# A change to a kernel

A Trainium2 kernel in raw Bass. Each change is traced through the code before it is run; then its result is given, and at the end why.

## The inputs

The reference program's inputs, by name, type and shape:

~~~text
dense_ctx: float32 [1024, 16]
ids: int32 [1024, 32]
tbl_0: float32 [125000, 32]
tbl_1: float32 [125000, 32]
tbl_2: float32 [125000, 32]
tbl_3: float32 [1250, 32]
tbl_4: float32 [1000, 32]
tbl_5: float32 [1000, 32]
tbl_6: float32 [1250, 32]
tbl_7: float32 [12500, 32]
tbl_8: float32 [1250, 32]
tbl_9: float32 [125000, 32]
tbl_10: float32 [1000, 32]
tbl_11: float32 [125000, 32]
tbl_12: float32 [1000, 32]
tbl_13: float32 [12500, 32]
tbl_14: float32 [1250, 32]
tbl_15: float32 [12500, 32]
tbl_16: float32 [12500, 32]
tbl_17: float32 [1250, 32]
tbl_18: float32 [1250, 32]
tbl_19: float32 [125000, 32]
tbl_20: float32 [125000, 32]
tbl_21: float32 [12500, 32]
tbl_22: float32 [12500, 32]
tbl_23: float32 [1250, 32]
tbl_24: float32 [1000, 32]
tbl_25: float32 [1000, 32]
tbl_26: float32 [12500, 32]
tbl_27: float32 [1250, 32]
tbl_28: float32 [1250, 32]
tbl_29: float32 [1000, 32]
tbl_30: float32 [1000, 32]
tbl_31: float32 [1250, 32]
W_top1: float32 [272, 512]
b_top1: float32 [512]
W_top2: float32 [512, 256]
b_top2: float32 [256]
W_top3: float32 [256, 1]
L0_rec_filter_0: float32 [1, 1024, 128]
L0_rec_filter_1: float32 [1, 4096, 128]
~~~

## The kernel

This version passes the check below. Parts that the changes do not touch are left out, as marked.

~~~python
from contextlib import ExitStack
import concourse.bass as bass
from concourse import mybir
F32 = mybir.dt.float32
F32R = mybir.dt.float32r
BF16 = mybir.dt.bfloat16
I32 = mybir.dt.int32
U32 = mybir.dt.uint32
ALU = mybir.AluOpType
ACT = mybir.ActivationFunctionType
AX = mybir.AxisListType
P = 128
FIELDS = 32
DIM = 32
BATCH = 1024
N1 = 128
N2 = 128
COLS = 512
B_TILE = COLS // DIM
TILES = BATCH // B_TILE
BLOCKS = BATCH // P
T_BLOCK = TILES // BLOCKS
PARTS = 3
XROWS = PARTS * FIELDS
H_CHUNK = 8
M_CHUNK = P // H_CHUNK
FORMS = FIELDS // H_CHUNK
TURNS = N1 // M_CHUNK
MG = TURNS // 2
GROUPS = 2 * FORMS
GCOLS = MG * COLS
S_CHUNK = P // FIELDS
SHIFTS = FIELDS // 2 // S_CHUNK
HALF = FIELDS // 2
KINDS = "PFPPPPFV"
LEAD = {"P": 5, "V": 5, "F": 1}
FULL = [g for g in range(GROUPS) if KINDS[g] == "F"]
SPLIT = [g for g in range(GROUPS) if KINDS[g] != "F"]
ON_POOL = [g for g in range(GROUPS) if KINDS[g] == "P"]
ON_DVE = [g for g in range(GROUPS) if KINDS[g] == "V"]
Z_RING = 3
HI_RING = 4
LO_RING = 3
POOL_CUTS = 1
MAKES = [sorted(((s + LEAD[KINDS[g]]) // GROUPS, g) for g in range(GROUPS)
                if (s + LEAD[KINDS[g]]) % GROUPS == g) for s in range(GROUPS)]
L1_AT = (3, 7)
ORDER = [made for step in MAKES for made in step]
AHEAD_OF = {g: ahead for ahead, g in ORDER}
FIRST = [g for ahead, g in ORDER if ahead]
LAST = [g for ahead, g in ORDER if not ahead]
MADE = FIRST + LAST
PAIRS = [MADE[2 * f:2 * f + 2] for f in range(FORMS)]
FORM_OF = [MADE.index(g) // 2 for g in range(GROUPS)]
HALF_OF = [MADE.index(g) % 2 for g in range(GROUPS)]
FORMS_AT = {0: (0, 2), 1: (0, 3), 2: (1, 0), 6: (1, 1)}
SELECTORS = FORMS + 1 + SHIFTS + 1
# ... lines 58 to 61 left out
CTX = 16
def ring_slot(parity, g, size):
    return (len(SPLIT) * parity + SPLIT.index(g)) % size
def slot_before(parity, g, size):
    at = len(SPLIT) * parity + SPLIT.index(g)
    back = next(n for n in range(1, 2 * len(SPLIT) + 1) if (at - n) % (2 * len(SPLIT)) % size == at % size)
    r = SPLIT.index(g) - back
    return -(r // len(SPLIT)), SPLIT[r % len(SPLIT)]
LAST_IN = sorted((max(g for g in SPLIT if ring_slot((TILES - 1) % 2, g, Z_RING) == n), n) for n in range(Z_RING))
T1_SLOT, T2_SLOT, H_SLOT = (n for _, n in LAST_IN)
def build_dlrm(nc, ctx_t, ids, tables, w_top1, b_top1, w_top2, b_top2, w_top3, filt0, filt0_t, filt1, selectors, out):
    es = ExitStack()
    with es:
        def sb(name, shape, dt):
            return es.enter_context(nc.sbuf_tensor(name, shape, dt))
        def sem(name):
            return es.enter_context(nc.semaphore(name))
        idx_now = sb("idx_now", [P, FIELDS], I32)
        emb = sb("emb", [P, FIELDS, DIM], F32)
        emb_t = sb("emb_t", [P, DIM, 32], F32)
        parts = sb("parts", [P, PARTS, 2, DIM, B_TILE], BF16)
        xs = sb("xs", [XROWS, 2 * T_BLOCK * COLS], BF16)
        sel = sb("sel", [XROWS, SELECTORS, P], BF16)
        rep = sb("rep", [P, COLS], F32)
        z1 = sb("z1", [P, MG, COLS], F32)
        z1_half = sb("z1_half", [3 * 32, COLS], F32)
        half_hl = sb("half_hl", [3 * 32, COLS], F32R)
        w0_lhh = sb("w0_lhh", [3 * 32, N1], F32R)
        w0 = sb("w0", [P, SHIFTS + 1, N1], F32)
        w1_hi = sb("w1_hi", [P, len(SPLIT), MG, N2], F32R)
        w1_lo = sb("w1_lo", [P, len(SPLIT), MG, N2], F32R)
        w1_full = sb("w1_full", [P, len(FULL), MG, N2], F32)
        prev = sb("prev", [P, 2, TURNS, COLS], F32)
        z = sb("z", [P, Z_RING + 1, GCOLS], F32)
        z_hi = sb("z_hi", [P, HI_RING, GCOLS], F32R)
        z_lo = sb("z_lo", [P, LO_RING, GCOLS], F32R)
        cur2 = sb("cur2", [P, DIM, B_TILE], F32)
        sums = sb("sums", [P, 2, BATCH], F32)
        ids_sb = sums[:, 1, BATCH - BLOCKS * FIELDS:BATCH].bitcast(I32).rearrange("p (k f) -> p k f", k=BLOCKS)
        w1_in_ring = z[:].rearrange("p r c -> p (r c)")[:, 0:len(SPLIT) * MG * N2]
        bias1 = sb("bias1", [P, TOP1 // P], F32)
        bias2 = sb("bias2", [P, TOP2 // P], F32)
        w3 = sb("w3", [P, TOP2 // P], F32)
        w0_t = z[:, Z_RING, 0:(SHIFTS + 1) * N1].rearrange("p (s n) -> p s n", n=N1)
        t1_w = z[:, T1_SLOT, 0:2 * TOP1].rearrange("p (k n) -> p k n", k=2)
        t1_wc = z[0:CTX, T1_SLOT, 2 * TOP1:3 * TOP1]
        t2_w = z[:, T2_SLOT, 0:4 * TOP2].rearrange("p (k n) -> p k n", k=4)
        ctx_sb = z[0:CTX, T2_SLOT, 4 * TOP2:4 * TOP2 + BATCH]
        hidden = [z[:, H_SLOT, :], z[:, Z_RING, :]]
        emb_tiles = emb_t[:].rearrange("p d (s b) -> p s d b", s=2)
        y = emb_t[0:1, :, :].rearrange("p d b -> p (d b)")
        ps = es.enter_context(nc.psum_tensor("ps", [P, 8, COLS], F32))
        X_BANK, S_BANK, ACC1, ACC2 = 0, 2, 4, 6
        ids_in = sem("ids_in")
        w0_in = sem("w0_in")
# ... lines 117 to 122 left out
        emb_taken = sem("emb_taken")
        part_ready = sem("part_ready")
        rest_ready = sem("rest_ready")
        parts_ready = sem("parts_ready")
        xs_first = sem("xs_first")
        xs_ready = sem("xs_ready")
        sel_ready = sem("sel_ready")
        w0_ready = sem("w0_ready")
        w1_hi_ready = sem("w1_hi_ready")
        w1_lo_ready = sem("w1_lo_ready")
        s_ready = sem("s_ready")
        rep_ready = sem("rep_ready")
        z1_ready = sem("z1_ready")
        half_hi = sem("half_hi")
        half_lo = sem("half_lo")
        w0_hi = sem("w0_hi")
        w0_lo = sem("w0_lo")
        l1_done = sem("l1_done")
        relu1_done = sem("relu1_done")
        sum1_done = sem("sum1_done")
# ... lines 143 to 150 left out
        cur2_free = sem("cur2_free")
# ... lines 152 to 154 left out
        TURN_DMAS = (2 * (MG - 1), 2 * (TURNS - MG))
        XS_DMAS = 4 * PARTS
        def spread_to(k):
            return 16 * XS_DMAS * k + 16 * (XS_DMAS - PARTS)
        def groups_to(t, g):
            return GROUPS * t + (g + 1)
        def made_to(t, g):
            if isinstance(t, int) and t == 0 and AHEAD_OF[g]:
                return FIRST.index(g) + 1
            if isinstance(t, int) and t == TILES - 1 and not AHEAD_OF[g]:
                return len(FIRST) + GROUPS * t + LAST.index(g) + 1
            return GROUPS * (t - AHEAD_OF[g]) + (len(FIRST) + ORDER.index((AHEAD_OF[g], g)) + 1)
        def rank(kind, t, g):
            return len(kind) * t + (kind.index(g) + 1)
        def z_slot(parity, g):
            return Z_RING if g in FULL else ring_slot(parity, g, Z_RING)
        def form_to(t, f):
            return FORMS * t + (f + 1)
        def reused(t, g, size):
            return not (isinstance(t, int) and slot_before(t % 2, g, size)[0] > t)
        def makes(t, parity, s):
            return [(t + ahead, g, parity ^ ahead) for ahead, g in MAKES[s]
                    if not (ahead and isinstance(t, int) and t == TILES - 1)]
        def at_start(t):
            return isinstance(t, int) and t == 0
        def every_tile(eng, tile):
            tile(0, 0, True)
            with eng.Fori(0, (TILES - 4) // 2) as i:
                tile(2 * i + 1, 1, True)
                tile(2 * i + 2, 0, True)
            tile(TILES - 3, 1, True)
            tile(TILES - 2, 0, False)
            tile(TILES - 1, 1, False)
        def every_tile_by_block(eng, tile):
            tile(0, 0, True)
            with eng.Fori(0, BLOCKS - 1) as k:
                tile(T_BLOCK * k + 1, 1, True)
                for part in range(PARTS):
                    tile(T_BLOCK * k + 2 + part, part % 2, True, k + 1, part)
                with eng.Fori(0, 2) as i:
                    tile(T_BLOCK * k + 2 * i + 5, 1, True)
                    tile(T_BLOCK * k + 2 * i + 6, 0, True)
            with eng.Fori(0, 2) as i:
                tile(TILES - T_BLOCK + 2 * i + 1, 1, True)
                tile(TILES - T_BLOCK + 2 * i + 2, 0, True)
            tile(TILES - 3, 1, True)
            tile(TILES - 2, 0, False)
            tile(TILES - 1, 1, False)
        block = es.enter_context(nc.Block())
        @block.sync
        def _(sp):
            sp.dma_start(ids_sb, ids.rearrange("(k p) f -> p k f", p=P)).then_inc(ids_in, 16)
            sp.dma_start(z[0:XROWS, 2, 0:SELECTORS * P], selectors).then_inc(sel_in, 16)
            sp.dma_start(w0[:], filt0).then_inc(w0_in, 16)
            sp.dma_start(w0_t, filt0_t).then_inc(w0_in, 16)
            sp.dma_start(w1_in_ring, filt1[:, 0:len(SPLIT) * MG * N2]).then_inc(w1_in, 16)
            for n in range(len(FULL)):
                sp.dma_start(w1_full[:, n, :, :].rearrange("p m n -> p (m n)"),
                             filt1[:, (len(SPLIT) + n) * MG * N2:(len(SPLIT) + n + 1) * MG * N2]).then_inc(small_in, 16)
            with nc.allow_non_contiguous_dma(reason="a few hundred bias and weight elements"):
                sp.dma_start(bias1[:], b_top1.rearrange("(c p) -> p c", p=P)).then_inc(small_in, 16)
                sp.dma_start(bias2[:], b_top2.rearrange("(c p) -> p c", p=P)).then_inc(small_in, 16)
                sp.dma_start(w3[:], w_top3.rearrange("(c p) o -> p (c o)", p=P)).then_inc(small_in, 16)
            def value(x):
                return x if isinstance(x, int) else sp.snap(x)
            def spread_parts(k):
                ready = value(k + 1)
                places = [value((k % 2) * (T_BLOCK * COLS) + q * 2 * COLS) for q in range(4)]
                sp.wait_ge(parts_ready, ready)
                for q, at in enumerate(places):
                    for part in range(PARTS):
                        sp.dma_start(xs[part * FIELDS:(part + 1) * FIELDS, bass.ds(at, 2 * COLS)],
                                     parts[q * 32:(q + 1) * 32, part, :, :, :].rearrange("p s d b -> p (s d b)")
                                     ).then_inc(xs_first if isinstance(k, int) and q == 0 else xs_ready, 16)
            def turn_prev(t, parity):
                ready = value(t + 1)
                sp.wait_ge(relu1_done, ready)
                for turn in range(1, TURNS):
                    cut = P - turn * M_CHUNK
                    done = turned[parity][turn // MG]
                    sp.dma_start(prev[0:cut, parity, turn, :],
                                 prev[turn * M_CHUNK:P, parity, 0, :]).then_inc(done, 16)
                    sp.dma_start(prev[cut:P, parity, turn, :],
                                 prev[0:turn * M_CHUNK, parity, 0, :]).then_inc(done, 16)
            spread_parts(0)
            turn_prev(0, 0)
            turn_prev(1, 1)
            def tile(t, parity, more, block=None, part=None):
                if not at_start(t) and not (isinstance(t, int) and t == TILES - 1):
                    turn_prev(t + 1, 1 - parity)
                if part == PARTS - 1:
                    spread_parts(block)
            every_tile_by_block(sp, tile)
            for g, _ in LAST_IN[:2]:
                if g in ON_POOL:
                    sp.wait_ge(lo_pool, rank(ON_POOL, TILES - 1, g))
                else:
                    sp.wait_ge(lo_dve, rank(ON_DVE, TILES - 1, g))
            sp.dma_start(t1_w, w_top1[0:2 * P, :].rearrange("(k p) n -> p k n", p=P)).then_inc(tower_in, 16)
            sp.dma_start(t1_wc, w_top1[2 * P:2 * P + CTX, :]).then_inc(tower_in, 16)
            sp.dma_start(ctx_sb, ctx_t).then_inc(tower_in, 16)
            sp.dma_start(t2_w, w_top2.rearrange("(k p) n -> p k n", p=P)).then_inc(tower_in, 16)
            sp.wait_ge(t_act, 14)
            sp.dma_start(out.rearrange("b o -> o b"), y).then_inc(y_out, 16)
            sp.wait_ge(y_out, 16)
        @block.gpsimd
        def _(pool):
            def gather(k, fields, idx):
                for f in fields:
                    nc.gpsimd.indirect_dma_start(
                        emb[:, f, :], None, tables[f],
                        bass.IndirectOffsetOnAxis(idx[:, f:f + 1].bitcast(U32), 0)).then_inc(gathered, 16)
            pool.wait_ge(ids_in, 16)
            gather(0, range(FIELDS), ids_sb[:, 0, :])
# ... lines 269 to 272 left out
            def low_part(t, g, parity):
                if g not in ON_POOL:
                    return
                pool.wait_ge(hi_ready, rank(SPLIT, t, g))
                back, used = slot_before(parity, g, LO_RING)
                if reused(t, g, LO_RING):
                    pool.wait_ge(mm_done, groups_to(t - back, used))
                for n in range(POOL_CUTS):
                    c = slice(n * GCOLS // POOL_CUTS, (n + 1) * GCOLS // POOL_CUTS)
                    last = nc.gpsimd.tensor_tensor(z_lo[:, ring_slot(parity, g, LO_RING), c],
                                                   z[:, z_slot(parity, g), c],
                                                   z_hi[:, ring_slot(parity, g, HI_RING), c].bitcast(F32),
                                                   ALU.subtract)
                last.then_inc(lo_pool, 1)
            for g in FIRST:
                low_part(0, g, 0)
            def tile(t, parity, k=None, fields=()):
                left = list(fields)
                for s in range(GROUPS):
                    for made in makes(t, parity, s):
                        low_part(*made)
                        if left and made[1] in ON_POOL:
                            gather(k, [left.pop(0)], idx_now)
                if left:
                    gather(k, left, idx_now)
            shares = [5, 5, 5, 5, 5, 4, 3, 0]
            by_tile = [range(sum(shares[:n]), sum(shares[:n + 1])) for n in range(T_BLOCK)]
            def half_before(k):
                for n in range(2):
                    tile(T_BLOCK * k + n + 1, (n + 1) % 2, k + 1, by_tile[6 + n])
            def half_after(k, more):
                if more:
                    pool.wait_ge(gathered, 16 * FIELDS * (k + 2))
                    nc.gpsimd.tensor_copy(idx_now[:], ids_sb[:, bass.ds(k + 2, 1), :].rearrange(
                        "p o f -> p (o f)")).then_inc(idx_ready, 1)
                    pool.wait_ge(idx_ready, k + 2)
                    pool.wait_ge(emb_taken, k + 2)
                for n in range(6):
                    tile(T_BLOCK * k + n + 3, (n + 1) % 2, k + 2, by_tile[n] if more else ())
# ... lines 312 to 322 left out
        def _(act):
            act.wait_ge(sel_in, 16)
            nc.scalar.activation(sel[:].rearrange("p k n -> p (k n)"), z[0:XROWS, 2, 0:SELECTORS * P],
                                 ACT.Copy).then_inc(sel_ready, 1)
            act.wait_ge(w0_ready, 1)
            nc.scalar.activation(w0_lhh[:], w0[0:96, SHIFTS, :], ACT.Copy).then_inc(w0_hi, 1)
            act.wait_ge(w1_in, 16)
            nc.scalar.activation(w1_hi[:].rearrange("p g m n -> p (g m n)"), w1_in_ring,
                                 ACT.Copy).then_inc(w1_hi_ready, 1)
            act.wait_ge(w1_hi_ready, 1)
            act.sem_inc(acc2_free, 2)
            def take_rep(t, first=False):
                act.wait_ge(s_ready, 4 * t + 1)
                if not first:
                    act.wait_ge(z1_ready, 3 * t)
                nc.scalar.activation(rep[:], ps[:, S_BANK, :], ACT.Copy).then_inc(rep_ready, 1)
            def relu1(t, parity, first=False):
                act.wait_ge(l1_done, t + 1)
                if not first:
                    act.wait_ge(z_ready, made_to(t - 2, LAST[-1]))
                    for half in range(2):
                        act.wait_ge(turned[parity][half], 16 * TURN_DMAS[half] * (t // 2))
                    act.wait_ge(sum1_done, t - 1)
                nc.scalar.activation(prev[:, parity, 0, :], ps[:, ACC1 + parity, :], ACT.Relu).then_inc(relu1_done, 1)
            def relu2(t, parity):
                act.wait_ge(mm_done, GROUPS * (t + 1))
                act.wait_ge(cur2_free, t + 1)
                nc.scalar.activation(cur2[:].rearrange("p d b -> p (d b)"), ps[:, ACC2 + parity, :],
                                     ACT.Relu).then_inc(acc2_free, 1)
            def high_part(t, g, parity):
                if g not in SPLIT:
                    return
                act.wait_ge(z_ready, made_to(t, g))
                back, used = slot_before(parity, g, HI_RING)
                if reused(t, g, HI_RING):
                    act.wait_ge(mm_done, groups_to(t - back, used))
                nc.scalar.activation(z_hi[:, ring_slot(parity, g, HI_RING), :], z[:, z_slot(parity, g), :],
                                     ACT.Copy).then_inc(hi_ready, 1)
            def high_half(t, first=False):
                act.wait_ge(z1_ready, 3 * t + 3)
                if not first:
                    act.wait_ge(l1_done, t)
                nc.scalar.activation(half_hl[:], z1_half[:], ACT.Copy).then_inc(half_hi, 1)
            def cast_part(k, part):
                if part == 0:
                    act.wait_ge(emb_taken, k + 1)
                    if not isinstance(k, int):
                        act.wait_ge(xs_ready, spread_to(k - 1))
                else:
                    act.wait_ge(rest_ready, 2 * k + part)
                nc.scalar.activation(parts[:, part, :, :, :], emb_tiles, ACT.Copy).then_inc(
                    parts_ready if part == PARTS - 1 else part_ready, 1)
            for part in range(PARTS):
                cast_part(0, part)
            for t in range(2):
                take_rep(t, t == 0)
                if t == 1:
                    high_part(0, FIRST[0], 0)
                high_half(t, t == 0)
                relu1(t, t, True)
            for g in FIRST[1:]:
                high_part(0, g, 0)
            def tile(t, parity, more, block=None, part=None):
                for s in range(GROUPS):
                    if block is not None and s == 3:
                        cast_part(block, part)
                    if s == 0 and not at_start(t) and not (isinstance(t, int) and t == TILES - 1):
                        relu1(t + 1, 1 - parity)
                    if more and s == 0:
                        take_rep(t + 2)
                    if s == 1 and not at_start(t):
                        relu2(t - 1, 1 - parity)
                    for made in makes(t, parity, s):
                        high_part(*made)
                    if more and s == 4:
                        high_half(t + 2)
            every_tile_by_block(act, tile)
            relu2(TILES - 1, 1)
            act.wait_ge(small_in, 16 * (3 + len(FULL)))
            act.wait_ge(mm_done, GROUPS * TILES)
            for half in range(2):
                for o in range(4):
                    act.wait_ge(t_mm, 4 * half + o + 1)
                    nc.scalar.activation(hidden[half][:, o * COLS:(o + 1) * COLS], ps[:, 4 * half + o, :],
                                         ACT.Relu, bias=bias1[:, o:o + 1]).then_inc(t_act, 1)
            for half in range(2):
                for o in range(2):
                    act.wait_ge(t_mm, 8 + 2 * half + o + 1)
                    nc.scalar.activation(z1[:, 2 * half + o, :], ps[:, 2 * half + o, :],
                                         ACT.Relu, bias=bias2[:, o:o + 1]).then_inc(t_act, 1)
            for half in range(2):
                act.wait_ge(t_mm, 12 + half + 1)
                nc.scalar.activation(y[0:1, half * COLS:(half + 1) * COLS], ps[0:1, 4 + half, :],
                                     ACT.Copy).then_inc(t_act, 1)
        @block.vector
        def _(dve):
            def take_emb(k):
                dve.wait_ge(gathered, 16 * FIELDS * (k + 1))
                if not isinstance(k, int):
                    dve.wait_ge(parts_ready, k)
                nc.vector.transpose(emb_t[:], emb[:].rearrange("p h d -> p d h")).then_inc(emb_taken, 1)
            def take_rest(k, part):
                dve.wait_ge(part_ready, 2 * k + part + 1)
                nc.vector.tensor_tensor(emb_tiles, emb_tiles, parts[:, part, :, :, :],
                                        ALU.subtract).then_inc(rest_ready, 1)
            def z1_part(t, n, first=False):
                dve.wait_ge(s_ready, 4 * t + 2 + n)
                if n == 0:
                    dve.wait_ge(rep_ready, t + 1)
                    if not first:
                        dve.wait_ge(l1_done, t)
                if n < 2:
                    nc.vector.tensor_tensor(z1[:, 2 * n:2 * n + 2, :], ps[:, S_BANK:S_BANK + 2, :],
                                            rep[:, None, :].to_broadcast([P, 2, COLS]), ALU.mult).then_inc(z1_ready, 1)
                else:
                    nc.vector.tensor_tensor(z1_half[:], ps[0:96, S_BANK, :], rep[0:96, :],
                                            ALU.mult).then_inc(z1_ready, 1)
            def sum1(t, parity):
                dve.wait_ge(relu1_done, t + 1)
                nc.vector.tensor_reduce(sums[:, 0, bass.ds(B_TILE * t, B_TILE)],
                                        prev[:, parity, 0, :].rearrange("p (d b) -> p b d", d=DIM),
                                        AX.X, ALU.add).then_inc(sum1_done, 1)
            def sum2(t):
                dve.wait_ge(acc2_free, t + 3)
                nc.vector.tensor_reduce(sums[:, 1, bass.ds(B_TILE * t, B_TILE)],
                                        cur2[:].rearrange("p d b -> p b d"), AX.X, ALU.add).then_inc(cur2_free, 1)
            def product(t, g, parity):
                half = HALF_OF[g]
                dve.wait_ge(x_ready, form_to(t, FORM_OF[g]))
                if g in FIRST[:2]:
                    dve.wait_ge(turned[parity][half], 16 * TURN_DMAS[half] * (t // 2 + 1))
                if g in FULL:
                    n = FULL.index(g) - 1
                    if n >= 0 or not at_start(t):
                        dve.wait_ge(mm_done, groups_to(t, FULL[n]) if n >= 0 else groups_to(t - 1, FULL[n]))
                elif reused(t, g, Z_RING):
                    back, used = slot_before(parity, g, Z_RING)
                    if used in ON_POOL:
                        dve.wait_ge(lo_pool, rank(ON_POOL, t - back, used))
                    else:
                        dve.wait_ge(lo_dve, rank(ON_DVE, t - back, used))
                nc.vector.tensor_tensor(z[:, z_slot(parity, g), :].rearrange("p (m c) -> p m c", m=MG),
                                        ps[:, X_BANK + FORM_OF[g] % 2, None, :].to_broadcast([P, MG, COLS]),
                                        prev[:, parity, half * MG:(half + 1) * MG, :], ALU.mult).then_inc(z_ready, 1)
            def low_part(t, g, parity):
                if g not in ON_DVE:
                    return
                dve.wait_ge(hi_ready, rank(SPLIT, t, g))
                back, used = slot_before(parity, g, LO_RING)
                if reused(t, g, LO_RING):
                    dve.wait_ge(mm_done, groups_to(t - back, used))
                nc.vector.tensor_tensor(z_lo[:, ring_slot(parity, g, LO_RING), :], z[:, z_slot(parity, g), :],
                                        z_hi[:, ring_slot(parity, g, HI_RING), :].bitcast(F32),
                                        ALU.subtract).then_inc(lo_dve, 1)
            def low_half(t):
                dve.wait_ge(half_hi, t + 1)
                nc.vector.tensor_tensor(half_hl[64:96, :], z1_half[64:96, :], half_hl[64:96, :].bitcast(F32),
                                        ALU.subtract).then_inc(half_lo, 1)
            nc.vector.memset(cur2[:], 0.0).then_inc(cur2_free, 1)
            dve.wait_ge(w0_in, 32)
            nc.vector.tensor_tensor(w0[:], w0[:], w0_t, ALU.add).then_inc(w0_ready, 1)
            dve.wait_ge(w0_hi, 1)
            nc.vector.tensor_tensor(w0_lhh[0:32, :], w0[0:32, SHIFTS, :], w0_lhh[0:32, :].bitcast(F32),
                                    ALU.subtract).then_inc(w0_lo, 1)
            dve.wait_ge(w1_hi_ready, 1)
            nc.vector.tensor_tensor(w1_lo[:].rearrange("p g m n -> p (g m n)"), w1_in_ring,
                                    w1_hi[:].rearrange("p g m n -> p (g m n)").bitcast(F32),
                                    ALU.subtract).then_inc(w1_lo_ready, 1)
            dve.wait_ge(w1_lo_ready, 1)
            dve.wait_ge(sel_ready, 1)
            take_emb(0)
            take_rest(0, 0)
            take_rest(0, 1)
            for t in range(2):
                for n in range(3):
                    if t == 1 and n == 2:
                        product(0, FIRST[0], 0)
                    z1_part(t, n, t == 0)
                low_half(t)
                if t == 0:
                    sum1(0, 0)
            def lows(pending, made):
                for one in pending:
                    low_part(*one)
                return [one for one in made if one[1] in ON_DVE]
            assert all(g in ON_POOL for g in FIRST)
            for g in FIRST[1:]:
                product(0, g, 0)
            def tile(t, parity, more, block=None, part=None):
                pending = []
                for s in range(GROUPS):
                    if block is not None and s == 2:
                        take_emb(block) if part == 0 else take_rest(block, part - 1)
                    if more and 1 <= s <= 3:
                        z1_part(t + 2, s - 1)
                    if s == 2 and not (isinstance(t, int) and t == TILES - 1):
                        sum1(t + 1, 1 - parity)
                    if s == 4 and not at_start(t):
                        sum2(t - 1)
                    made = makes(t, parity, s)
                    for one in made:
                        product(*one)
                    if made:
                        pending = lows(pending, made)
                    if more and s == 6:
                        low_half(t + 2)
                lows(pending, [])
# ... lines 530 to 532 left out
        def _(pe):
            def columns(t):
                return xs[:, bass.ds((t % (2 * T_BLOCK)) * COLS, COLS)]
            def spread(bank, form, t):
                return nc.tensor.matmul(ps[:, bank, :], sel[:, form, :], columns(t), start=True, stop=True)
            def l1_piece(t, n, first=False):
                if n == 0:
                    if isinstance(t, int) and t < 2:
                        pe.wait_ge(xs_first, 16 * PARTS)
                    else:
                        pe.wait_ge(xs_ready, spread_to(t // T_BLOCK))
                    if not first:
                        pe.wait_ge(z1_ready, 3 * t)
                    spread(S_BANK, FORMS, t).then_inc(s_ready, 1)
                elif n == 1:
                    pe.wait_ge(rep_ready, t + 1)
                    spread(S_BANK, FORMS + 1, t)
                    spread(S_BANK + 1, FORMS + 2, t).then_inc(s_ready, 1)
                elif n == 2:
                    pe.wait_ge(z1_ready, 3 * t + 1)
                    spread(S_BANK, FORMS + 3, t)
                    spread(S_BANK + 1, FORMS + 4, t).then_inc(s_ready, 1)
                else:
                    pe.wait_ge(z1_ready, 3 * t + 2)
                    spread(S_BANK, FORMS + 5, t).then_inc(s_ready, 1)
            def l1_matmuls(t, parity, n, first=False):
                if n == 0:
                    pe.wait_ge(z1_ready, 3 * t + 2)
                    if not first:
                        pe.wait_ge(relu1_done, t - 1)
                acc = ps[:, ACC1 + parity, :]
                for s in (2 * n, 2 * n + 1):
                    nc.tensor.matmul(acc, w0[:, s, :], z1[:, s, :], start=(s == 0), stop=False)
                if n == 1:
                    pe.wait_ge(half_lo, t + 1)
                    nc.tensor.matmul(acc, w0_lhh[:], half_hl[:], start=False, stop=True).then_inc(l1_done, 1)
            def x_form(t, f):
                if f >= 2:
                    pe.wait_ge(z_ready, made_to(t, PAIRS[f - 2][1]))
                elif not at_start(t):
                    pe.wait_ge(z_ready, made_to(t - 1, PAIRS[f + 2][1]))
                spread(X_BANK + f % 2, f, t).then_inc(x_ready, 1)
            def group(t, g, parity):
                acc = ps[:, ACC2 + parity, :]
                if g in FULL:
                    pe.wait_ge(z_ready, made_to(t, g))
                    for m in range(MG):
                        last = nc.tensor.matmul(acc, w1_full[:, FULL.index(g), m, :],
                                                z[:, Z_RING, m * COLS:(m + 1) * COLS],
                                                start=(g == 0 and m == 0), stop=(g == GROUPS - 1 and m == MG - 1))
                else:
                    hi = z_hi[:, ring_slot(parity, g, HI_RING), :]
                    lo = z_lo[:, ring_slot(parity, g, LO_RING), :]
                    pe.wait_ge(hi_ready, rank(SPLIT, t, g))
                    for m in range(MG):
                        c = slice(m * COLS, (m + 1) * COLS)
                        nc.tensor.matmul(acc, w1_lo[:, SPLIT.index(g), m, :], hi[:, c], start=(g == 0 and m == 0), stop=False)
                        nc.tensor.matmul(acc, w1_hi[:, SPLIT.index(g), m, :], hi[:, c], start=False, stop=False)
                    if g in ON_POOL:
                        pe.wait_ge(lo_pool, rank(ON_POOL, t, g))
                    else:
                        pe.wait_ge(lo_dve, rank(ON_DVE, t, g))
                    for m in range(MG):
                        c = slice(m * COLS, (m + 1) * COLS)
                        last = nc.tensor.matmul(acc, w1_hi[:, SPLIT.index(g), m, :], lo[:, c], start=False,
                                                stop=(g == GROUPS - 1 and m == MG - 1))
                last.then_inc(mm_done, 1)
            pe.wait_ge(sel_ready, 1)
            pe.wait_ge(w0_ready, 1)
            pe.wait_ge(w0_lo, 1)
            for t in range(2):
                for n in range(4):
                    l1_piece(t, n, t == 0)
# ... lines 606 to 609 left out
                l1_matmuls(t, t, 1, True)
            pe.wait_ge(w1_lo_ready, 1)
            pe.wait_ge(small_in, 16 * (3 + len(FULL)))
            def tile(t, parity, more):
                pe.wait_ge(acc2_free, t + 1)
                for g in range(GROUPS):
                    if more and g < 4:
                        l1_piece(t + 2, g)
                    if g in FORMS_AT:
                        ahead, f = FORMS_AT[g]
                        if not (ahead and isinstance(t, int) and t == TILES - 1):
                            x_form(t + ahead, f)
                    group(t, g, parity)
                    if more and g in L1_AT:
                        l1_matmuls(t + 2, parity, L1_AT.index(g))
            every_tile(pe, tile)
            pe.wait_ge(tower_in, 64)
            pe.wait_ge(z_ready, GROUPS * TILES)
            for half in range(2):
                c = slice(half * COLS, (half + 1) * COLS)
                pe.wait_ge(cur2_free, TILES - 31 if half == 0 else TILES + 1)
                for o in range(4):
                    n = slice(o * P, (o + 1) * P)
                    acc = ps[:, 4 * half + o, :]
                    nc.tensor.matmul(acc, t1_wc[:, n], ctx_sb[:, c], start=True, stop=False)
                    nc.tensor.matmul(acc, t1_w[:, 0, n], sums[:, 0, c], start=False, stop=False)
                    nc.tensor.matmul(acc, t1_w[:, 1, n], sums[:, 1, c], start=False, stop=True).then_inc(t_mm, 1)
            for half in range(2):
                pe.wait_ge(t_act, 4 * (half + 1))
                for o in range(2):
                    for k in range(4):
# ... lines 641 to 643 left out
            for half in range(2):
                pe.wait_ge(t_act, 8 + 2 * (half + 1))
                for k in range(2):
                    last = nc.tensor.matmul(ps[0:1, 4 + half, :], w3[:, k:k + 1], z1[:, 2 * half + k, :],
                                            start=(k == 0), stop=(k == 1))
                last.then_inc(t_mm, 1)
def selector_matrix():
    import numpy as np
    sel = np.zeros((PARTS, FIELDS, SELECTORS, P), np.float32)
    for row in range(P):
        j, low = row // 32, row % 32
        for f in range(FORMS):
            sel[:, H_CHUNK * f + row // M_CHUNK, f, row] = 1.0
        sel[:, low, FORMS, row] = 1.0
        for s in range(SHIFTS):
            sel[:, (low + S_CHUNK * s + j) % FIELDS, FORMS + 1 + s, row] = 1.0
        sel[:, (low + HALF) % FIELDS, FORMS + 1 + SHIFTS, row] = 1.0
    return sel.reshape(XROWS, SELECTORS * P)
def kernel(**inputs):
# ... lines 663 to 668 left out
    filt0 = np.zeros((P, SHIFTS + 1, N1), np.float32)
    filt0_t = np.zeros((P, SHIFTS + 1, N1), np.float32)
# ... lines 671 to 693 left out
    d = {n: nc.dram_tensor(n, x.shape, mybir.dt.from_np(x.dtype), kind="ExternalInput").ap() for n, x in arrays.items()}
    out = nc.dram_tensor("y_dram", (BATCH, 1), F32, kind="ExternalOutput").ap()
# ... lines 696 to 700 left out
~~~

## The check

Each version is built for the chip and then run in the instruction-level simulator with its race detector on. The run must end, and the outputs must be finite and agree with the reference within bounds. A version can fail by a data race, a semaphore race, a deadlock, NaN or inf, wrong values, a read of memory that it has not written, or a refusal by the build. The simulator fills memory that was never written with NaN and refuses most reads of bytes that still belong to an earlier tile.

## Change 1, to the kernel above

~~~diff
--- before.py
+++ after.py
@@ -32,6 +32,7 @@
 S_CHUNK = P // FIELDS
 SHIFTS = FIELDS // 2 // S_CHUNK
 HALF = FIELDS // 2
+Z1_SPLIT = 1
 KINDS = "PFPPPPFV"
 LEAD = {"P": 5, "V": 5, "F": 1}
 FULL = [g for g in range(GROUPS) if KINDS[g] == "F"]
@@ -67,6 +68,8 @@
     back = next(n for n in range(1, 2 * len(SPLIT) + 1) if (at - n) % (2 * len(SPLIT)) % size == at % size)
     r = SPLIT.index(g) - back
     return -(r // len(SPLIT)), SPLIT[r % len(SPLIT)]
+HIGH_FIRST_AT = 1
+LOW_FIRST_AT = 2
 LAST_IN = sorted((max(g for g in SPLIT if ring_slot((TILES - 1) % 2, g, Z_RING) == n), n) for n in range(Z_RING))
 T1_SLOT, T2_SLOT, H_SLOT = (n for _, n in LAST_IN)
 def build_dlrm(nc, ctx_t, ids, tables, w_top1, b_top1, w_top2, b_top2, w_top3, filt0, filt0_t, filt1, selectors, out):
@@ -79,15 +82,18 @@
         idx_now = sb("idx_now", [P, FIELDS], I32)
         emb = sb("emb", [P, FIELDS, DIM], F32)
         emb_t = sb("emb_t", [P, DIM, 32], F32)
-        parts = sb("parts", [P, PARTS, 2, DIM, B_TILE], BF16)
+        part_now = sb("part_now", [P, 2, DIM, B_TILE], BF16)
         xs = sb("xs", [XROWS, 2 * T_BLOCK * COLS], BF16)
         sel = sb("sel", [XROWS, SELECTORS, P], BF16)
         rep = sb("rep", [P, COLS], F32)
         z1 = sb("z1", [P, MG, COLS], F32)
-        z1_half = sb("z1_half", [3 * 32, COLS], F32)
         half_hl = sb("half_hl", [3 * 32, COLS], F32R)
         w0_lhh = sb("w0_lhh", [3 * 32, N1], F32R)
-        w0 = sb("w0", [P, SHIFTS + 1, N1], F32)
+        w0 = sb("w0", [P, SHIFTS - Z1_SPLIT, N1], F32)
+        w0_hi = sb("w0_hi", [P, Z1_SPLIT, N1], F32R)
+        w0_lo = sb("w0_lo", [P, Z1_SPLIT, N1], F32R)
+        z1_hi = sb("z1_hi", [P, Z1_SPLIT, COLS], F32R)
+        z1_lo = sb("z1_lo", [P, Z1_SPLIT, COLS], F32R)
         w1_hi = sb("w1_hi", [P, len(SPLIT), MG, N2], F32R)
         w1_lo = sb("w1_lo", [P, len(SPLIT), MG, N2], F32R)
         w1_full = sb("w1_full", [P, len(FULL), MG, N2], F32)
@@ -96,13 +102,16 @@
         z_hi = sb("z_hi", [P, HI_RING, GCOLS], F32R)
         z_lo = sb("z_lo", [P, LO_RING, GCOLS], F32R)
         cur2 = sb("cur2", [P, DIM, B_TILE], F32)
+        z1_half = cur2[0:3 * 32, :, :].rearrange("p d b -> p (d b)")
         sums = sb("sums", [P, 2, BATCH], F32)
         ids_sb = sums[:, 1, BATCH - BLOCKS * FIELDS:BATCH].bitcast(I32).rearrange("p (k f) -> p k f", k=BLOCKS)
         w1_in_ring = z[:].rearrange("p r c -> p (r c)")[:, 0:len(SPLIT) * MG * N2]
         bias1 = sb("bias1", [P, TOP1 // P], F32)
         bias2 = sb("bias2", [P, TOP2 // P], F32)
         w3 = sb("w3", [P, TOP2 // P], F32)
-        w0_t = z[:, Z_RING, 0:(SHIFTS + 1) * N1].rearrange("p (s n) -> p s n", n=N1)
+        w0_in_ring = z[:, Z_RING, 0:2 * (SHIFTS + 1) * N1].rearrange("p (h s n) -> p h s n", h=2, n=N1)
+        first_parts = z[:, Z_RING, 0:PARTS * COLS].bitcast(BF16).rearrange(
+            "p (r s d b) -> p r s d b", r=PARTS, s=2, d=DIM)
         t1_w = z[:, T1_SLOT, 0:2 * TOP1].rearrange("p (k n) -> p k n", k=2)
         t1_wc = z[0:CTX, T1_SLOT, 2 * TOP1:3 * TOP1]
         t2_w = z[:, T2_SLOT, 0:4 * TOP2].rearrange("p (k n) -> p k n", k=4)
@@ -123,7 +132,6 @@
         emb_taken = sem("emb_taken")
         part_ready = sem("part_ready")
         rest_ready = sem("rest_ready")
-        parts_ready = sem("parts_ready")
         xs_first = sem("xs_first")
         xs_ready = sem("xs_ready")
         sel_ready = sem("sel_ready")
@@ -135,8 +143,10 @@
         z1_ready = sem("z1_ready")
         half_hi = sem("half_hi")
         half_lo = sem("half_lo")
-        w0_hi = sem("w0_hi")
-        w0_lo = sem("w0_lo")
+        z1_hi_ready = sem("z1_hi_ready")
+        z1_lo_ready = sem("z1_lo_ready")
+        w0_hi_ready = sem("w0_hi_ready")
+        w0_lo_ready = sem("w0_lo_ready")
         l1_done = sem("l1_done")
         relu1_done = sem("relu1_done")
         sum1_done = sem("sum1_done")
@@ -156,6 +166,8 @@
         XS_DMAS = 4 * PARTS
         def spread_to(k):
             return 16 * XS_DMAS * k + 16 * (XS_DMAS - PARTS)
+        def part_to(k, part):
+            return PARTS * k + (part + 1)
         def groups_to(t, g):
             return GROUPS * t + (g + 1)
         def made_to(t, g):
@@ -205,8 +217,8 @@
         def _(sp):
             sp.dma_start(ids_sb, ids.rearrange("(k p) f -> p k f", p=P)).then_inc(ids_in, 16)
             sp.dma_start(z[0:XROWS, 2, 0:SELECTORS * P], selectors).then_inc(sel_in, 16)
-            sp.dma_start(w0[:], filt0).then_inc(w0_in, 16)
-            sp.dma_start(w0_t, filt0_t).then_inc(w0_in, 16)
+            sp.dma_start(w0_in_ring[:, 0, :, :], filt0).then_inc(w0_in, 16)
+            sp.dma_start(w0_in_ring[:, 1, :, :], filt0_t).then_inc(w0_in, 16)
             sp.dma_start(w1_in_ring, filt1[:, 0:len(SPLIT) * MG * N2]).then_inc(w1_in, 16)
             for n in range(len(FULL)):
                 sp.dma_start(w1_full[:, n, :, :].rearrange("p m n -> p (m n)"),
@@ -217,15 +229,22 @@
                 sp.dma_start(w3[:], w_top3.rearrange("(c p) o -> p (c o)", p=P)).then_inc(small_in, 16)
             def value(x):
                 return x if isinstance(x, int) else sp.snap(x)
-            def spread_parts(k):
-                ready = value(k + 1)
+            def spread_first():
+                for q in range(4):
+                    for part in range(PARTS):
+                        if q == 0:
+                            sp.wait_ge(part_ready, part_to(0, part))
+                        sp.dma_start(xs[part * FIELDS:(part + 1) * FIELDS, q * 2 * COLS:(q + 1) * 2 * COLS],
+                                     first_parts[q * 32:(q + 1) * 32, part, :, :, :].rearrange(
+                                         "p s d b -> p (s d b)")).then_inc(xs_first if q == 0 else xs_ready, 16)
+            def spread_part(k, part):
+                ready = value(part_to(k, part))
                 places = [value((k % 2) * (T_BLOCK * COLS) + q * 2 * COLS) for q in range(4)]
-                sp.wait_ge(parts_ready, ready)
+                sp.wait_ge(part_ready, ready)
                 for q, at in enumerate(places):
-                    for part in range(PARTS):
-                        sp.dma_start(xs[part * FIELDS:(part + 1) * FIELDS, bass.ds(at, 2 * COLS)],
-                                     parts[q * 32:(q + 1) * 32, part, :, :, :].rearrange("p s d b -> p (s d b)")
-                                     ).then_inc(xs_first if isinstance(k, int) and q == 0 else xs_ready, 16)
+                    sp.dma_start(xs[part * FIELDS:(part + 1) * FIELDS, bass.ds(at, 2 * COLS)],
+                                 part_now[q * 32:(q + 1) * 32, :, :, :].rearrange("p s d b -> p (s d b)")
+                                 ).then_inc(xs_ready, 16)
             def turn_prev(t, parity):
                 ready = value(t + 1)
                 sp.wait_ge(relu1_done, ready)
@@ -236,14 +255,14 @@
                                  prev[turn * M_CHUNK:P, parity, 0, :]).then_inc(done, 16)
                     sp.dma_start(prev[cut:P, parity, turn, :],
                                  prev[0:turn * M_CHUNK, parity, 0, :]).then_inc(done, 16)
-            spread_parts(0)
+            spread_first()
             turn_prev(0, 0)
             turn_prev(1, 1)
             def tile(t, parity, more, block=None, part=None):
                 if not at_start(t) and not (isinstance(t, int) and t == TILES - 1):
                     turn_prev(t + 1, 1 - parity)
-                if part == PARTS - 1:
-                    spread_parts(block)
+                if block is not None:
+                    spread_part(block, part)
             every_tile_by_block(sp, tile)
             for g, _ in LAST_IN[:2]:
                 if g in ON_POOL:
@@ -325,7 +344,8 @@
             nc.scalar.activation(sel[:].rearrange("p k n -> p (k n)"), z[0:XROWS, 2, 0:SELECTORS * P],
                                  ACT.Copy).then_inc(sel_ready, 1)
             act.wait_ge(w0_ready, 1)
-            nc.scalar.activation(w0_lhh[:], w0[0:96, SHIFTS, :], ACT.Copy).then_inc(w0_hi, 1)
+            nc.scalar.activation(w0_lhh[:], w0_in_ring[0:96, 0, SHIFTS, :], ACT.Copy).then_inc(w0_hi_ready, 1)
+            nc.scalar.activation(w0_hi[:], w0_in_ring[:, 0, 0:Z1_SPLIT, :], ACT.Copy).then_inc(w0_hi_ready, 1)
             act.wait_ge(w1_in, 16)
             nc.scalar.activation(w1_hi[:].rearrange("p g m n -> p (g m n)"), w1_in_ring,
                                  ACT.Copy).then_inc(w1_hi_ready, 1)
@@ -347,6 +367,8 @@
             def relu2(t, parity):
                 act.wait_ge(mm_done, GROUPS * (t + 1))
                 act.wait_ge(cur2_free, t + 1)
+                if not (isinstance(t, int) and t >= TILES - 2):
+                    act.wait_ge(half_lo, t + 3)
                 nc.scalar.activation(cur2[:].rearrange("p d b -> p (d b)"), ps[:, ACC2 + parity, :],
                                      ACT.Relu).then_inc(acc2_free, 1)
             def high_part(t, g, parity):
@@ -362,20 +384,26 @@
                 act.wait_ge(z1_ready, 3 * t + 3)
                 if not first:
                     act.wait_ge(l1_done, t)
-                nc.scalar.activation(half_hl[:], z1_half[:], ACT.Copy).then_inc(half_hi, 1)
+                nc.scalar.activation(half_hl[:], z1_half, ACT.Copy).then_inc(half_hi, 1)
+            def high_first(t):
+                act.wait_ge(z1_ready, 3 * t + 1)
+                nc.scalar.activation(z1_hi[:], z1[:, 0:Z1_SPLIT, :], ACT.Copy).then_inc(z1_hi_ready, 1)
             def cast_part(k, part):
                 if part == 0:
                     act.wait_ge(emb_taken, k + 1)
-                    if not isinstance(k, int):
-                        act.wait_ge(xs_ready, spread_to(k - 1))
                 else:
                     act.wait_ge(rest_ready, 2 * k + part)
-                nc.scalar.activation(parts[:, part, :, :, :], emb_tiles, ACT.Copy).then_inc(
-                    parts_ready if part == PARTS - 1 else part_ready, 1)
+                if isinstance(k, int):
+                    place = first_parts[:, part, :, :, :]
+                else:
+                    act.wait_ge(xs_ready, spread_to(k - 1) + 64 * part)
+                    place = part_now[:]
+                nc.scalar.activation(place, emb_tiles, ACT.Copy).then_inc(part_ready, 1)
             for part in range(PARTS):
                 cast_part(0, part)
             for t in range(2):
                 take_rep(t, t == 0)
+                high_first(t)
                 if t == 1:
                     high_part(0, FIRST[0], 0)
                 high_half(t, t == 0)
@@ -394,6 +422,8 @@
                         relu2(t - 1, 1 - parity)
                     for made in makes(t, parity, s):
                         high_part(*made)
+                    if more and s == HIGH_FIRST_AT:
+                        high_first(t + 2)
                     if more and s == 4:
                         high_half(t + 2)
             every_tile_by_block(act, tile)
@@ -419,11 +449,12 @@
             def take_emb(k):
                 dve.wait_ge(gathered, 16 * FIELDS * (k + 1))
                 if not isinstance(k, int):
-                    dve.wait_ge(parts_ready, k)
+                    dve.wait_ge(part_ready, part_to(k - 1, PARTS - 1))
                 nc.vector.transpose(emb_t[:], emb[:].rearrange("p h d -> p d h")).then_inc(emb_taken, 1)
             def take_rest(k, part):
-                dve.wait_ge(part_ready, 2 * k + part + 1)
-                nc.vector.tensor_tensor(emb_tiles, emb_tiles, parts[:, part, :, :, :],
+                dve.wait_ge(part_ready, part_to(k, part))
+                place = first_parts[:, part, :, :, :] if isinstance(k, int) else part_now[:]
+                nc.vector.tensor_tensor(emb_tiles, emb_tiles, place,
                                         ALU.subtract).then_inc(rest_ready, 1)
             def z1_part(t, n, first=False):
                 dve.wait_ge(s_ready, 4 * t + 2 + n)
@@ -435,7 +466,8 @@
                     nc.vector.tensor_tensor(z1[:, 2 * n:2 * n + 2, :], ps[:, S_BANK:S_BANK + 2, :],
                                             rep[:, None, :].to_broadcast([P, 2, COLS]), ALU.mult).then_inc(z1_ready, 1)
                 else:
-                    nc.vector.tensor_tensor(z1_half[:], ps[0:96, S_BANK, :], rep[0:96, :],
+                    dve.wait_ge(cur2_free, 1 if isinstance(t, int) and t < 2 else t - 1)
+                    nc.vector.tensor_tensor(z1_half, ps[0:96, S_BANK, :], rep[0:96, :],
                                             ALU.mult).then_inc(z1_ready, 1)
             def sum1(t, parity):
                 dve.wait_ge(relu1_done, t + 1)
@@ -474,16 +506,26 @@
                 nc.vector.tensor_tensor(z_lo[:, ring_slot(parity, g, LO_RING), :], z[:, z_slot(parity, g), :],
                                         z_hi[:, ring_slot(parity, g, HI_RING), :].bitcast(F32),
                                         ALU.subtract).then_inc(lo_dve, 1)
+            def low_first(t):
+                dve.wait_ge(z1_hi_ready, t + 1)
+                nc.vector.tensor_tensor(z1_lo[:], z1[:, 0:Z1_SPLIT, :],
+                                        z1_hi[:].bitcast(F32), ALU.subtract).then_inc(z1_lo_ready, 1)
             def low_half(t):
                 dve.wait_ge(half_hi, t + 1)
                 nc.vector.tensor_tensor(half_hl[64:96, :], z1_half[64:96, :], half_hl[64:96, :].bitcast(F32),
                                         ALU.subtract).then_inc(half_lo, 1)
             nc.vector.memset(cur2[:], 0.0).then_inc(cur2_free, 1)
             dve.wait_ge(w0_in, 32)
-            nc.vector.tensor_tensor(w0[:], w0[:], w0_t, ALU.add).then_inc(w0_ready, 1)
-            dve.wait_ge(w0_hi, 1)
-            nc.vector.tensor_tensor(w0_lhh[0:32, :], w0[0:32, SHIFTS, :], w0_lhh[0:32, :].bitcast(F32),
-                                    ALU.subtract).then_inc(w0_lo, 1)
+            w0_sum = w0_in_ring[:, 0, :, :]
+            nc.vector.tensor_tensor(w0_sum, w0_sum, w0_in_ring[:, 1, :, :], ALU.add).then_inc(w0_ready, 1)
+            dve.wait_ge(w0_ready, 1)
+            nc.vector.tensor_copy(w0[:], w0_sum[:, Z1_SPLIT:SHIFTS, :]).then_inc(w0_lo_ready, 1)
+            dve.wait_ge(w0_hi_ready, 2)
+            nc.vector.tensor_tensor(w0_lhh[0:32, :], w0_sum[0:32, SHIFTS, :], w0_lhh[0:32, :].bitcast(F32),
+                                    ALU.subtract).then_inc(w0_lo_ready, 1)
+            nc.vector.tensor_tensor(w0_lo[:], w0_sum[:, 0:Z1_SPLIT, :], w0_hi[:].bitcast(F32),
+                                    ALU.subtract).then_inc(w0_lo_ready, 1)
+            dve.wait_ge(w0_lo_ready, 3)
             dve.wait_ge(w1_hi_ready, 1)
             nc.vector.tensor_tensor(w1_lo[:].rearrange("p g m n -> p (g m n)"), w1_in_ring,
                                     w1_hi[:].rearrange("p g m n -> p (g m n)").bitcast(F32),
@@ -498,6 +540,8 @@
                     if t == 1 and n == 2:
                         product(0, FIRST[0], 0)
                     z1_part(t, n, t == 0)
+                    if n == 1:
+                        low_first(t)
                 low_half(t)
                 if t == 0:
                     sum1(0, 0)
@@ -506,6 +550,7 @@
                     low_part(*one)
                 return [one for one in made if one[1] in ON_DVE]
             assert all(g in ON_POOL for g in FIRST)
+            dve.wait_ge(xs_ready, spread_to(0))
             for g in FIRST[1:]:
                 product(0, g, 0)
             def tile(t, parity, more, block=None, part=None):
@@ -513,12 +558,14 @@
                 for s in range(GROUPS):
                     if block is not None and s == 2:
                         take_emb(block) if part == 0 else take_rest(block, part - 1)
+                    if s == 3 and not at_start(t):
+                        sum2(t - 1)
                     if more and 1 <= s <= 3:
                         z1_part(t + 2, s - 1)
+                    if more and s == LOW_FIRST_AT:
+                        low_first(t + 2)
                     if s == 2 and not (isinstance(t, int) and t == TILES - 1):
                         sum1(t + 1, 1 - parity)
-                    if s == 4 and not at_start(t):
-                        sum2(t - 1)
                     made = makes(t, parity, s)
                     for one in made:
                         product(*one)
@@ -561,8 +608,14 @@
                     if not first:
                         pe.wait_ge(relu1_done, t - 1)
                 acc = ps[:, ACC1 + parity, :]
-                for s in (2 * n, 2 * n + 1):
-                    nc.tensor.matmul(acc, w0[:, s, :], z1[:, s, :], start=(s == 0), stop=False)
+                for s in range(max(2 * n, Z1_SPLIT), 2 * n + 2):
+                    nc.tensor.matmul(acc, w0[:, s - Z1_SPLIT, :], z1[:, s, :], start=(s == Z1_SPLIT), stop=False)
+                if n == 0:
+                    pe.wait_ge(z1_lo_ready, t + 1)
+                    for s in range(Z1_SPLIT):
+                        nc.tensor.matmul(acc, w0_lo[:, s, :], z1_hi[:, s, :], start=False, stop=False)
+                        nc.tensor.matmul(acc, w0_hi[:, s, :], z1_hi[:, s, :], start=False, stop=False)
+                        nc.tensor.matmul(acc, w0_hi[:, s, :], z1_lo[:, s, :], start=False, stop=False)
                 if n == 1:
                     pe.wait_ge(half_lo, t + 1)
                     nc.tensor.matmul(acc, w0_lhh[:], half_hl[:], start=False, stop=True).then_inc(l1_done, 1)
@@ -598,8 +651,7 @@
                                                 stop=(g == GROUPS - 1 and m == MG - 1))
                 last.then_inc(mm_done, 1)
             pe.wait_ge(sel_ready, 1)
-            pe.wait_ge(w0_ready, 1)
-            pe.wait_ge(w0_lo, 1)
+            pe.wait_ge(w0_lo_ready, 3)
             for t in range(2):
                 for n in range(4):
                     l1_piece(t, n, t == 0)
~~~

### Trace

1. The diff, hunk by hunk.
- New constants: Z1_SPLIT = 1, HIGH_FIRST_AT = 1, LOW_FIRST_AT = 2.
- `parts` becomes the one-part `part_now`. `w0` shrinks to 3 chunks. `w0_hi`, `w0_lo`, `z1_hi`, `z1_lo` are new tensors.
- `z1_half` becomes a view of `cur2[0:96]`. `w0_in_ring` and `first_parts` are views of `z` slot 3.
- `parts_ready` goes. `z1_hi_ready`, `z1_lo_ready`, `w0_hi_ready`, `w0_lo_ready` arrive, and `part_to` counts 3 per block.
- Sync: w0 loads into the ring; `spread_first` and `spread_part` replace `spread_parts`.
- Scalar: w0 splits, `relu2` waits on `half_lo`, `high_first` is added, `cast_part` gets new places.
- Vector: new part waits, a `cur2_free` wait, `low_first`, new w0 preparation, an `xs_ready` wait, `sum2` moved from s=4 to s=3.
- PE: l1 chunk 0 is split into three matmuls; the start wait is `w0_lo_ready` 3.

2. Space and shapes. Per partition, old `parts`+`z1_half`+`w0` took 6144+2048+2560 = 10752 B. The new set takes 2048+1536+512+512+2048+2048 = 8704 B, so the total falls. `first_parts` is 1536 fp32 = 3072 bf16 = 3·2·32·16. `w0_in_ring` is 2·5·128 = 1280 columns. Both fit the 2048 columns of slot 3. `w1_in_ring` is 3072 flat columns (slots 0 and 1) and the selectors lie in slot 2, so neither touches slot 3.

3. Does `first_parts` overwrite w0 too early? `cast_part(0, 0)` waits `emb_taken` 1. The transpose that raises it comes after `dve.wait_ge(w0_lo_ready, 3)`, so all three vector consumers have finished. Those in turn waited `w0_hi_ready` 2, both scalar reads. The in-place sum is followed by `dve.wait_ge(w0_ready, 1)`, which the Trainium skill's VectorE page requires for a same-engine read after write. Both chains are complete.

4. When is slot 3 next written? MAKES gives s0: g1, g5; s2: g7; s3: g0 ahead; s5: g6, g2 ahead; s6: g3 ahead; s7: g4 ahead. FIRST is [0,2,3,4], all split, so the first F product is g1 in tile 0. Before it stands `dve.wait_ge(xs_ready, spread_to(0))` = 144 = 9 DMAs, which is q=1..3 times three parts. The q=0 DMAs count on `xs_first`: PE waits 48 there before its first `s_ready`, and `z1_part(0, 0)` waits `s_ready`. All twelve reads precede the overwrite. Could later DMAs meet the 144? They need `part_ready` 4, which comes from block 1's `cast_part`, itself behind 144. They cannot.

5. The single `part_now`. For k=1 the casts wait `xs_ready` 144, 208, 272. Each `spread_part` adds 4·16 = 64, ending at 336 = `spread_to(1)`. Part 1's cast also waits `rest_ready` 2k+1, so `take_rest(k, 0)` has read the buffer. Part 0 of the next block waits `spread_to(k-1)`, covering the last part's DMAs. `take_emb(k)` waits part_to(k-1, 2) = 3k, so the last cast has read `emb_t`.

6. Is `xs` now overwritten earlier than PE allows? `spread_part(k+1, 0)` sits in sync tile 8k+2, after `turn_prev(8k+3)` waited `relu1_done` 8k+4. That needs `l1_done` from PE tile 8k+1. The half being replaced was last read in PE tile 8k-1 (`x_form(t, 3)` at g=1). The Trainium skill's TensorE page states that matmuls complete in program order, so this is ordered.

7. The alias `z1_half` on `cur2`.
- Prologue: the memset gives `cur2_free` 1, and `z1_part(0, 2)` waits 1. The part for t=1 follows `low_half(0)`, which waited `half_hi`.
- Tile 0: `z1_part(2, 2)` waits 1 (2-1); no relu2 has run. `low_half(2)` brings `half_lo` to 3.
- Tile 1: `relu2(0)` waits `half_lo` 3, so both reads of z1_half are over. `sum2(0)` at s=3 waits `acc2_free` 3 and gives `cur2_free` 2. `z1_part(3, 2)`, later in the same s=3, waits 2.
- Middle tile t: `sum2(t-1)` gives t+1, `z1_part(t+2, 2)` waits t+1, and `relu2(t)` waits `half_lo` t+3.
- Last: `relu2(61)` waits 64, the full count. 62 and 63 skip the wait; no z1_half remains.

8. Does the moved `sum2` close a cycle? At vector tile t, s=3, it needs `relu2(t-1)` on scalar at s=1, hence `mm_done` 8t. PE tile t-1 needs g7's low part, which vector issued at s=3 of tile t-1, and g6's product at s=5 of tile t-1. `relu2(t-1)` also needs `half_lo` t+2, issued at s=6 of tile t-1, and `cur2_free` t from tile t-1's sum2. Everything lies in earlier vector code.

9. Does `low_first` hang? At s=2 it waits `z1_hi_ready` t+3 from scalar s=1. `high_first(t+2)` waits `z1_ready` 3(t+2)+1, from vector s=1. In the prologue `high_first(1)` stands before `high_part(0, FIRST[0], 0)`, while vector puts `low_first(1)` before that product; the orders agree. PE takes the result at g=3, after all four l1 pieces were issued.

10. Reuse of `z1_hi`/`z1_lo`. `high_first(t+2)` follows `relu1(t+1)`, which waited `l1_done` t+2, so PE finished the previous z1_hi. For tile 0, `relu1(1)` ran in the prologue. `z1_lo` is guarded because `z1_part(t+2, 0)` waits `l1_done` t+2. The vector read of z1_hi is covered through `z1_lo_ready` and PE.

11. PE accumulation. At n=0 the range is s=1 only, with start=True; then lo·hi, hi·hi and hi·lo accumulate. n=1 takes s=2,3 at w0 indices 1,2, then stops with half. All 3 w0 chunks and the split chunk are used once. The dropped lo·lo term is negligible. The new subtractions have SBUF inputs starting on equal partitions (0 or 64).

12. Partly left out: the PE prologue lines, the end of vector and pool code, and kernel. Nothing printed still names `parts_ready` or the old w0 semaphores. The three spreads per loop body snap more register values; whether the builder minds is not shown.

13. Weighing: no printed line yields a fault. The riskiest new access is `relu2` overwriting `cur2` while it serves as z1_half, closed by `act.wait_ge(half_lo, t + 3)`; its reverse is closed by the `cur2_free` wait in `z1_part`. The forecast is that the version should pass, with the fp32-to-bf16 view and register use as residual doubt.

Verdict before the run: it passes the check (chance of passing: 83 in 100).

### Result

The version passed the check.

## Why change 1 passed

A near version failed with a data race:

~~~text
RaceCondition: Single-core race (core 0)
WRITE(cur2) without proper synchronization with prior op READ(cur2) which is DVE instruction #47, but this WRITE is only synchronized with DVE instructions through #43.
Prior Instruction I-2347 : DVE TensorReduce out=[dt.float32@sums_set:R[DVE_tmp_2354][[2048, 128], [1, 16]]] in=[dt.float32@cur2_set:[[512, 128], [1, 16], [16, 32]]] op=AluOpType.add axis=AxisListType.X  update:S[cur2_free]++1
Current Instruction I-2359 : DVE TensorTensor wait:S[s_ready]>=R[DVE_tmp_2356] out=[dt.float32@cur2_set:[[512, 96], [1, 512]]] in=[dt.float32@ps_set+1024:[[4096, 96], [1, 512]], dt.float32@rep_set:[[512, 96], [1, 512]]] op=AluOpType.mult  update:S[z1_ready]++1
~~~

From that version to this one:

~~~diff
--- before.py
+++ after.py
@@ -467,4 +467,5 @@
                                             rep[:, None, :].to_broadcast([P, 2, COLS]), ALU.mult).then_inc(z1_ready, 1)
                 else:
+                    dve.wait_ge(cur2_free, 1 if isinstance(t, int) and t < 2 else t - 1)
                     nc.vector.tensor_tensor(z1_half, ps[0:96, S_BANK, :], rep[0:96, :],
                                             ALU.mult).then_inc(z1_ready, 1)
~~~

The most fragile point is `z1_half` becoming a view of `cur2[0:96]`. In each middle tile the vector queue runs `sum2(t-1)`, a reduce that reads `cur2`, and at the same `s == 3` runs `z1_part(t+2, 2)`, which writes `z1_half` over the same bytes.

The near version lacks only `dve.wait_ge(cur2_free, 1 if isinstance(t, int) and t < 2 else t - 1)`. Its message names this pair: I-2347, the TensorReduce that increments `cur2_free`, and I-2359, the TensorTensor that writes 96 partitions of `cur2`. The write waits only on `s_ready`, so it is ordered with vector work through #43, not #47. Queue order on one engine was not accepted as completion; that rule is the message's.

With the line, tile t's `sum2(t-1)` raises `cur2_free` to t+1 (one from the memset, t from reduces), and `z1_part(t+2, 2)` waits for (t+2)-1 = t+1. In tile 1 both are 2. The opposite direction is held by `act.wait_ge(half_lo, t + 3)` before `relu2(t)`, once the `low_half` of t+2 is over.

Whether the unwaited write would spoil the reduce on a chip was not run; the Trainium skill's VectorE page measures a stale read after a write, not this order.

The trace in hindsight. The forecast was right. Step 7 decided it: it counts both directions of the alias and pairs `sum2(0)` with the wait for 2, the ordering that the near version lacks.

One clause of step 3 is too wide: of the three vector consumers only the two subtractions waited `w0_hi_ready` 2, since the `tensor_copy` into `w0` stands before that wait; `w0_lo_ready` 3 still needs both subtractions, so the closure holds.

One closure in step 7 is thin. "follows `low_half(0)`, which waited `half_hi`" covers the scalar read only. The read by `low_half(0)` itself is closed by `z1_part(1, 0)` waiting `l1_done` 1, which PE raises after `half_lo` 1.

Step 13 ranks `relu2` as the riskier side; the near run broke on the reverse, which the step also names with its line. Step 12 rests on left-out lines and a guess about registers; the pass settles that doubt and the one about the bf16 view.

To carry over. When a scratch buffer is turned into a view of another buffer, pair every reader of the old contents with the next writer, including two compute instructions on one engine's queue, and check that a semaphore wait for the right count (or, on one engine's queue, an explicit drain) stands between them.
